# A change to a kernel

A Trainium2 kernel in Tile. Each change is traced through the code before it is run; then its result is given, and at the end why.

## The inputs

From the reference program:

~~~python
kernel_name = 'mk_gnn_ffn_d1_gnn_r16_0bcf02'
def setup_inputs(seed: int=0):
    np.random.seed(seed)
    _w = jnp.asarray
    def _rec_inputs():
        import jax
        import jax.numpy as jnp
        _gk = jax.random.key(seed)
        x = -0.0002117 + 1 * jax.random.normal(jax.random.fold_in(_gk, 1), (6250, 256), jnp.float32)
        _s = jax.random.randint(jax.random.fold_in(_gk, 2), (50000,), 0, 6250, jnp.int32)
        _d = jax.random.randint(jax.random.fold_in(_gk, 3), (50000,), 0, 6250, jnp.int32)
        _loop = jnp.arange(6250, dtype=jnp.int32)
        src = jnp.concatenate([_s, _d, _loop])
        dst = jnp.concatenate([_d, _s, _loop])
        _o = jnp.argsort(dst, stable=True)
        src = src[_o]
        dst = dst[_o]
        return (x, src, dst)
    x, src, dst = _rec_inputs()
    def _L0_gnn_setup():
        import jax, jax.numpy as jnp
        import numpy as np
        N_NODES = 6250
        N_EDGES = 100000
        IN_FEATS = 256
        OUT_FEATS = 256
        key = jax.random.key(seed)
        k1, k2, k3, k4, k5, k6 = jax.random.split(key, 6)
        h = jax.random.normal(k1, (N_NODES, IN_FEATS), dtype=jnp.float32)
        norm = jax.random.uniform(k2, (N_NODES, 1), dtype=jnp.float32)
        W = jax.random.normal(k3, (OUT_FEATS, IN_FEATS), dtype=jnp.float32) * (1.0 / np.sqrt(IN_FEATS))
        b = jax.random.normal(k4, (OUT_FEATS,), dtype=jnp.float32) * 0.01
        src = jax.random.randint(k5, (N_EDGES,), 0, N_NODES, dtype=jnp.int32)
        dst = jax.random.randint(k6, (N_EDGES,), 0, N_NODES, dtype=jnp.int32)
        return {'h': h, 'norm': norm, 'W': W, 'b': b, 'src': src, 'dst': dst}
    _L0_gnn_all = _L0_gnn_setup()
    _L0_gnn_in = {k: v for k, v in _L0_gnn_all.items() if k in ('W', 'b')}
    del _L0_gnn_all
    def _L0_ffn_setup():
        import jax, jax.numpy as jnp
        import numpy as np
        B, S, D, H, E, K = (8, 512, 256, 1024, 8, 2)
        key = jax.random.key(seed)
        ks = jax.random.split(key, 7)
        s_in = 1.0 / np.sqrt(D)
        s_hid = 1.0 / np.sqrt(H)
        return {'x': jax.random.normal(ks[0], (B, S, D), dtype=jnp.float32), 'Wg': jax.random.uniform(ks[1], (E, D), jnp.float32, -s_in, s_in), 'bg': jax.random.uniform(ks[2], (E,), jnp.float32, -s_in, s_in), 'W1': jax.random.uniform(ks[3], (E, H, D), jnp.float32, -s_in, s_in), 'b1': jax.random.uniform(ks[4], (E, H), jnp.float32, -s_in, s_in), 'W2': jax.random.uniform(ks[5], (E, D, H), jnp.float32, -s_hid, s_hid), 'b2': jax.random.uniform(ks[6], (E, D), jnp.float32, -s_hid, s_hid)}
    _L0_ffn_all = _L0_ffn_setup()
    _L0_ffn_in = {k: v for k, v in _L0_ffn_all.items() if k in ('Wg', 'bg', 'W1', 'b1', 'W2', 'b2')}
    del _L0_ffn_all
    return {'x': x, 'src': src, 'dst': dst, 'L0_gnn_W': _L0_gnn_in['W'], 'L0_gnn_b': _L0_gnn_in['b'], 'L0_ffn_Wg': _L0_ffn_in['Wg'], 'L0_ffn_bg': _L0_ffn_in['bg'], 'L0_ffn_W1': _L0_ffn_in['W1'], 'L0_ffn_b1': _L0_ffn_in['b1'], 'L0_ffn_W2': _L0_ffn_in['W2'], 'L0_ffn_b2': _L0_ffn_in['b2']}
~~~

## The kernel

This version passes the check below. Parts that the changes do not touch are left out, as marked.

~~~python
from contextlib import ExitStack
import concourse.bass as bass
import concourse.tile as tile
from concourse import mybir
from concourse._compat import with_exitstack
F32 = mybir.dt.float32
BF16 = mybir.dt.bfloat16
F16 = mybir.dt.float16
I32 = mybir.dt.int32
U32 = mybir.dt.uint32
SP = mybir.EngineType.SP
ACT = mybir.EngineType.Activation
AF = mybir.ActivationFunctionType
OP = mybir.AluOpType
PSUM = bass.MemoryType.PSUM
DRAM = bass.MemoryType.DRAM
P = 128
N = 6250
NT = 49
NP = NT * P
LAST = N - (NT - 1) * P
D = 256
E = 106250
NC = 831
PADS = NC * P - E
# ... lines 26 to 39 left out
UP = 2.0 ** 8
# ... lines 41 to 43 left out
HC = 64
GROUP = 7
SETS = ((0, 2), (2, 5), (5, 7))
SHIFT = 1.0 / 16
DONE = ((41, 30), (43, 32), (44, 33), (45, 35), (46, 37), (47, 39), (48, 40), (49, 41), (50, 43), (51, 44),
# ... lines 49 to 55 left out
def windows():
    spans = []
    for c in range(NC):
# ... lines 59 to 63 left out
        spans.append((lo // P, hi // P))
    return spans
SPANS = windows()
assert all(b - a <= 1 for a, b in SPANS)
FIRST = [min(c for c in range(NC) if SPANS[c][0] <= t <= SPANS[c][1]) for t in range(NT)]
FINAL = [max(c for c in range(NC) if SPANS[c][0] <= t <= SPANS[c][1]) for t in range(NT)]
class Shared:
    pass
def root(nc, pool, y, v, shape):
    r = pool.tile(shape, F32, name="rs")
    nc.scalar.activation(r, v, AF.Sqrt)
    nc.vector.reciprocal(y, r)
    s = pool.tile(shape, F32, name="rs2")
    nc.vector.tensor_mul(s, y, y)
    nc.vector.tensor_mul(s, s, v)
    nc.vector.tensor_scalar(s, s, -0.5, 1.5, op0=OP.mult, op1=OP.add)
    nc.vector.tensor_mul(y, y, s)
def root_of_column(nc, pool, v):
    half = pool.tile([P, 1], I32, name="rh")
    nc.vector.tensor_scalar(half, v.bitcast(I32), 1, None, op0=OP.arith_shift_right)
    y = pool.tile([P, 1], I32, name="ry")
    nc.vector.tensor_scalar(y, half, -1.0, float(0x5f3759df), op0=OP.mult, op1=OP.add)
    y = y.bitcast(F32)
    vh = pool.tile([P, 1], F32, name="rv")
    nc.vector.tensor_scalar(vh, v, -0.5, None, op0=OP.mult)
    s = pool.tile([P, 1], F32, name="rs")
    for _ in range(3):
        nc.vector.tensor_scalar(s, y, y, vh, op0=OP.mult, op1=OP.mult)
        nc.vector.tensor_scalar(y, s, 1.5, y, op0=OP.add, op1=OP.mult)
    return y
@with_exitstack
def in_order(ctx: ExitStack, tc: tile.TileContext, g: Shared):
    nc = tc.nc
    dram = ctx.enter_context(tc.tile_pool(name="fdram", bufs=1, space=DRAM))
    table = dram.tile([NP, 2 * D], F16, name="ftable")
    hq = dram.tile([QR + 2 * P, D], F32, name="fhq")
    yq = dram.tile([P + STEPS * FT, D], F32, name="fyq")
    with (tc.manual_schedule(), tc.tile_pool(name="fdeg", bufs=2) as deg,
          tc.tile_pool(name="fdegp", bufs=1, space=PSUM) as degp):
        zero = deg.tile([P, FT * D // P], F32, name="zero", bufs=1)
        nc.gpsimd.memset(zero, 0.0)
        for e in range(NE):
            nc.gpsimd.dma_start(hq[e * CAP:e * CAP + FT, :].rearrange("(p a) d -> p (a d)", p=P), zero)
        nc.gpsimd.dma_start(yq[0:P, :], zero[:, :D])
        rel = deg.tile([P, NC], I32, name="rel", bufs=1)
        nc.vector.tensor_copy(rel, g.rel)
        part = deg.tile([P, NC], I32, name="part", bufs=1)
        nc.vector.tensor_scalar(part, rel, 4, None, op0=OP.arith_shift_right)
        hi = deg.tile([P, NC], BF16, name="hi", bufs=1)
        nc.vector.tensor_copy(hi, part)
        part2 = deg.tile([P, NC], I32, name="part2", bufs=1)
        nc.vector.tensor_scalar(part2, rel, 15, None, op0=OP.bitwise_and)
        lo = deg.tile([P, NC], BF16, name="lo", bufs=1)
        nc.vector.tensor_copy(lo, part2)
        sixteen = deg.tile([P, 16, HC], BF16, name="sixteen", bufs=1)
        nc.vector.tensor_copy(sixteen, g.col_b[:, :16].unsqueeze(2).to_broadcast([P, 16, HC]))
        blank = deg.tile([P, GROUP * 8], BF16, name="blank", bufs=1)
        nc.vector.memset(blank, 0.0)
        fold = deg.tile([16, 8, P], F32, name="fold", bufs=1)
        st = deg.tile([P, NT, 6], F32, name="st", bufs=1)
        seen = 0
        counts = {}
        c16 = deg.tile([16, NT, 8], F32, name="c16", bufs=1)
        cut = deg.tile([P, 2, NT], F32, name="cut", bufs=1)
        def look(n):
            nonlocal seen
            for t in range(seen, min(seen + n, NT)):
                nc.vector.bn_stats(st[:, t, :], g.xr[:, t, :])
            seen = min(seen + n, NT)
        def tally(c0, n):
            ol = deg.tile([P, 16, HC], BF16, name="ol")
            nc.vector.tensor_tensor(ol[:, :, :n], sixteen[:, :, :n],
                                    lo[:, None, c0:c0 + n].to_broadcast([P, 16, n]), op=OP.is_equal)
            oh = deg.tile([P, 16, HC], BF16, name="oh")
            nc.vector.tensor_tensor(oh[:, :, :n], sixteen[:, :, :n],
                                    hi[:, None, c0:c0 + n].to_broadcast([P, 16, n]), op=OP.is_equal)
            for i in range(n):
                a, b = SPANS[c0 + i]
                parts = [(a, b)] if a // GROUP == b // GROUP else [(a, a), (b, b)]
                for u, v in parts:
                    k = u // GROUP
                    if k not in counts:
                        counts[k] = degp.tile([16, GROUP * 8], F32, name="count", bufs=2)
                        nc.tensor.matmul(counts[k], blank[:, 0:16], blank, start=True, stop=False)
                    nc.tensor.matmul(counts[k][:, (u - k * GROUP) * 8:(v + 1 - k * GROUP) * 8],
                                     ol[:, :, i], oh[:, (u - a) * 8:(v - a + 1) * 8, i],
                                     start=False, stop=(c0 + i == FINAL[k * GROUP + GROUP - 1]))
# ... lines 151 to 187 stand in the diff
            for i in range(GROUP):
                t = k * GROUP + i
                nc.scalar.activation(hf[k][:, i, :], g.xr[:, t, :], AF.Identity, bias=cut[:, 1, t:t + 1],
                                     scale=cut[:, 0, t:t + 1])
        def split(k):
            tab[k] = deg.tile([P, GROUP, 2 * D], F16, name="tab", bufs=3)
            nc.vector.tensor_copy(tab[k][:, :, 0:D], hf[k])
            nc.vector.tensor_sub(hf[k], hf[k], tab[k][:, :, 0:D])
        def stored(k):
# ... lines 197 to 240 stand in the diff
    psp = ctx.enter_context(tc.tile_pool(name="fpsp", bufs=2, space=PSUM))
    gw = keep.tile([P, 2, D], F32, name="gw")
    nc.sync.dma_start(gw, g.gW.rearrange("(k p) o -> p k o", p=P))
    gbs = keep.tile([P, D], F32, name="gbs")
    nc.sync.dma_start(gbs, g.gb.to_broadcast([P, D]))
    wg = keep.tile([P, 2, NE], F32, name="wg")
    nc.scalar.dma_start(wg, g.Wg.rearrange("(k p) e -> p k e", p=P))
    bgs = keep.tile([P, NE], F32, name="bgs")
    nc.scalar.dma_start(bgs, g.bg.to_broadcast([P, NE]))
    below = keep.tile([P, P], BF16, name="below")
    nc.vector.tensor_scalar(below, g.jp, 0.0, None, op0=OP.is_gt)
    every = keep.tile([P, P], BF16, name="every")
    nc.vector.memset(every, 1.0)
    pos = keep.tile([P, NT, 2], F32, name="pos")
    nc.vector.memset(pos, -1.0)
    at = keep.tile([P, NT, 2], F32, name="at")
    nc.vector.memset(at, float(LATER))
    bounds = keep.tile([P, NT, 2], F32, name="bounds")
    t0 = 0
    for step, t1 in DONE:
        nc.vector.memset(bounds[:, t0:t1, :], float(P + (step + 1) * FT))
        t0 = t1
    prob = keep.tile([P, NT, 2], F32, name="prob")
    rowat = keep.tile([P, NT, 2], I32, name="rowat")
    head = keep.tile([P, NE], F32, name="head")
    nc.vector.tensor_scalar(head, g.col_f[:, :NE], float(CAP), None, op0=OP.mult)
    filled = keep.tile([P, NE], F32, name="filled")
    nc.vector.tensor_copy(filled, head)
    taken = keep.tile([P, NE], F32, name="taken")
    nc.vector.tensor_copy(taken, head)
    valid = keep.tile([P, 1], F32, name="valid")
    nc.vector.tensor_scalar(valid, g.pid, float(LAST), None, op0=OP.is_lt)
    dump = keep.tile([P, 2], F32, name="dump")
    nc.vector.memset(dump[:, 0:1], float(QR))
    nc.vector.memset(dump[:, 1:2], float(QR + P))
    nc.vector.tensor_scalar(dump, dump, g.pid, None, op0=OP.add)
    none = keep.tile([P, 1], F32, name="none")
    nc.vector.tensor_scalar(none, valid, -1.0, 1.0, op0=OP.mult, op1=OP.add)
    nc.vector.tensor_scalar(dump, dump, none, None, op0=OP.mult)
    zero = keep.tile([P, FT * D // P], F32, name="zero")
    nc.gpsimd.memset(zero, 0.0)
    rowp = tc.tile_pool(name="frow", bufs=ROWS)
    rows, masks, sums = {}, {}, {}
    h2s, cnts, sels, tops, places, ixs = {}, {}, {}, {}, {}, {}
    scatters = []
    reads, writes = [], []
    last_pool = None
    def after(ins, others, why):
        for o in others:
            tc.add_manual_dep(ins.ins, o.ins.name,
                              mybir.DependencyInfo(mybir.DependencyClass.Sync, mybir.DependencyReason.DATA), reason=why)
    def free_order(ins, others, why):
        for o in others:
            tc.declare_no_dep(ins.ins, o.ins, reason=why)
    def gather(c):
        nonlocal last_pool
        rows[c] = rowpool.tile([P, 2 * D], F16, name="rows")
        last_pool = nc.gpsimd.indirect_dma_start(
            out=rows[c], out_offset=None, in_=table[:, :],
            in_offset=bass.IndirectOffsetOnAxis(ap=g.src[:, c:c + 1], axis=0))
    def mask(c):
        m = SPANS[c][1] - SPANS[c][0] + 1
        masks[c] = work.tile([P, 2 * P], F16, name="mask", bufs=MASKS + 3)
        nc.vector.tensor_scalar(masks[c][:, :m * P], g.col_b[:, :m * P], g.rel[:, c:c + 1], None, op0=OP.is_equal)
    def add_up(c):
        a, b = SPANS[c]
        for t in range(a, b + 1):
            if c == FIRST[t]:
                sums[t] = psp.tile([P, 2 * D], F32, name="ps")
            nc.tensor.matmul(sums[t], masks[c][:, (t - a) * P:(t - a + 1) * P], rows[c],
                             start=(c == FIRST[t]), stop=(c == FINAL[t]))
        del masks[c], rows[c]
    def centre():
        part = keep.tile([P, P], F32, name="part")
        nc.vector.memset(part, 1.0 / D)
        pm = psp.tile([P, D], F32, name="pt", bufs=1)
        for k in range(2):
            nc.tensor.matmul(pm, part, gw[:, k, :], start=(k == 0), stop=(k == 1))
        nc.vector.scalar_tensor_tensor(gbs, gbs, 1.0 / (D * SHIFT), pm, op0=OP.mult, op1=OP.subtract)
        for k in range(2):
# ... lines 321 to 325 left out
    def join(t):
        ps = sums.pop(t)
# ... lines 328 to 330 left out
    def turn_sum(t):
        pt = psp.tile([P, 2, P], F32, name="pt", bufs=1)
        u = whole.pop(t)
# ... lines 334 to 338 left out
    def linear(t):
        uT = turned_sums.pop(t)
# ... lines 341 to 344 left out
    def residual(t):
        xt = g.xr[:, t, :]
        nc.vector.scalar_tensor_tensor(xt, turned_sums.pop(t), g.norm[:, t:t + 1], xt, op0=OP.mult, op1=OP.add)
        st = work.tile([P, 6], F32, name="st")
        nc.vector.bn_stats(st, xt)
        mv = work.tile([P, 2], F32, name="mv")
        nc.vector.bn_aggr(mv, st)
        v = work.tile([P, 1], F32, name="v")
        nc.vector.tensor_scalar(v, mv[:, 1:2], EPS, None, op0=OP.add)
        rstd = root_of_column(nc, work, v)
        h2s[t] = work.tile([P, D], F32, name="h2", bufs=3)
        nc.vector.tensor_scalar(h2s[t], xt, mv[:, 0:1], rstd, op0=OP.subtract, op1=OP.mult)
# ... lines 357 to 363 left out
    def gate(t):
        hT = sels.pop(t)
# ... lines 366 to 369 left out
    def best(t):
        sc = work.tile([P, NE], F32, name="sc")
        nc.vector.tensor_add(sc, tops.pop(t), bgs)
# ... lines 373 to 381 left out
        if t == NT - 1:
            nc.vector.tensor_scalar(sel, sel, valid, None, op0=OP.mult)
# ... lines 384 to 395 left out
    def send(t):
        sel, both, ex = sels.pop(t)
        pp = places.pop(t)
        pr = prob[:, t, :]
        nc.vector.tensor_scalar(pr[:, 1:2], ex, 1.0, None, op0=OP.add)
        nc.vector.reciprocal(pr[:, 0:1], pr[:, 1:2])
# ... lines 402 to 407 left out
        for j in range(2):
            nc.vector.scalar_tensor_tensor(scr, sel[:, j], 1.0, place, op0=OP.mult, op1=OP.mult,
# ... lines 410 to 416 left out
        nc.vector.tensor_scalar(at[:, t, :], posf, float(LATER), None, op0=OP.add)
        if t == NT - 1:
            nc.vector.tensor_scalar(at[:, t, :], at[:, t, :], valid, None, op0=OP.mult)
    def scatter(t, j):
        nonlocal last_pool
# ... lines 422 to 426 left out
        scatters.append(s)
        last_pool = s
    steps = {}
    def choose(step):
# ... lines 431 to 441 left out
        nc.vector.scalar_tensor_tensor(upto, taken, float(FT), filled, op0=OP.add, op1=OP.min)
        first = work.tile([P, NE], F32, name="first")
        nc.vector.scalar_tensor_tensor(first, upto, -float(FT), head, op0=OP.add, op1=OP.max)
        of = work.tile([P, 3], F32, name="of")
        scr = work.tile([P, NE], F32, name="scr")
        for i, v in enumerate((first, taken, upto)):
            nc.vector.scalar_tensor_tensor(scr, which, 1.0, v, op0=OP.mult, op1=OP.mult, accum_out=of[:, i:i + 1])
        go = work.tile([P, 2], I32, name="go", bufs=4)
        nc.vector.tensor_scalar(go[:, 0:1], lf, float(P), None, op0=OP.mult)
# ... lines 451 to 456 left out
        nc.vector.tensor_scalar(to, of[:, 0:1], -1.0, float(P + step * FT - LATER), op0=OP.mult, op1=OP.add)
        mine = work.tile([P, NT, 2], F32, name="mine")
        nc.vector.tensor_scalar(mine, pos, of[:, 1:2], None, op0=OP.is_ge)
        nc.vector.scalar_tensor_tensor(mine, pos, of[:, 2:3], mine, op0=OP.is_lt, op1=OP.mult)
        nc.vector.scalar_tensor_tensor(at, mine, to, at, op0=OP.mult, op1=OP.add)
# ... lines 462 to 496 left out
    def down(step, i):
# ... lines 498 to 500 left out
            f["py"] = psp.tile([P, D], F32, name="py")
        for b in (2 * (i % 4), 2 * (i % 4) + 1):
            nc.tensor.matmul(f["py"], f["hid"][:, b, a * P:(a + 1) * P], f["w2"][:, b * D:(b + 1) * D],
                             start=(b == 0), stop=(b == HB - 1))
        if i % 4 == 3:
            y = work.tile([P, D], F32, name="y", bufs=4)
            nc.vector.tensor_add(y, f["py"], f["w2"][:, HB * D:])
# ... lines 508 to 510 left out
            writes.append((step, w))
        if i == 7:
            del steps[step]
    tasks = {}
    def plan_at(s, fn, *args):
        tasks.setdefault(s, []).append((fn, args))
    earliest = {}
    for t in range(NT):
        s = FINAL[t] + 1
# ... lines 520 to 536 left out
    all_sent = FINAL[NT - 1] + 1 + 16
# ... lines 538 to 541 left out
    def results(t0, t1, bound):
        nc.vector.scalar_tensor_tensor(rowat[:, t0:t1, :], at[:, t0:t1, :], bound, at[:, t0:t1, :],
                                       op0=OP.is_lt, op1=OP.mult)
    def read_back(pool, where, t, j, upto=STEPS):
# ... lines 546 to 550 left out
        reads.append(r)
        return t, j, yb
    def add_in(t, j, yb):
        nc.vector.scalar_tensor_tensor(g.xr[:, t, :], yb, prob[:, t, j:j + 1], g.xr[:, t, :],
                                       op0=OP.mult, op1=OP.add)
    def store(t0, t1, engine=None):
        engine = engine or nc.scalar
        full = min(t1, NT - 1)
        if full > t0:
            engine.dma_start(g.out[t0 * P:full * P, :].rearrange("(t p) d -> p t d", p=P), g.xr[:, t0:full, :])
        if t1 == NT:
            engine.dma_start(g.out[(NT - 1) * P:N, :], g.xr[:LAST, NT - 1, :])
    def next_piece(s):
        nonlocal cur, turned, done, ready
# ... lines 565 to 568 left out
        if turned == step or (ahead and cur >= (12 if s < NC else 14)):
# ... lines 570 to 584 left out
    with tc.manual_schedule():
        with rowp as rowpool:
# ... lines 587 to 590 left out
            for s in range(NC):
                if s + AHEAD < NC:
                    gather(s + AHEAD)
                if s + MASKS < NC:
                    mask(s + MASKS)
                add_up(s)
                for fn, args in tasks.pop(s, []):
                    fn(*args)
                next_piece(s)
        with tc.tile_pool(name="ftail", bufs=2) as pool:
            s = NC
            pend = []
            plan = list(DONE)
            got = asked = allowed = stored = 0
            latest = 0
            since = {}
            def take():
                nonlocal got, stored
                t, j, yb = pend.pop(0)
                add_in(t, j, yb)
                got += 1
                if got == 2 * stored + 11:
                    store(stored, stored + 4, nc.gpsimd)
                    stored += 4
            while done < USUAL or tasks or len(plan) > 1 or asked < 2 * allowed or pend:
                for fn, args in tasks.pop(s, []):
                    fn(*args)
# ... lines 618 to 631 left out
                if len(plan) > 1 and s > all_sent and done > plan[0][0] and s >= since.get(plan[0][0], 0) + 6 \
                        and asked == 2 * allowed:
                    step, t1 = plan.pop(0)
                    results(allowed, t1, float(P + (step + 1) * FT))
                    allowed = t1
                    latest = step
                if asked < 2 * allowed and s % 4:
                    pend.append(read_back(pool, rowat, asked // 2, asked % 2, latest))
# ... lines 640 to 671 left out
            nc.vector.tensor_reduce(missed, late, op=OP.add, axis=mybir.AxisListType.XY)
# ... lines 673 to 678 left out
            if stored < allowed:
                store(stored, allowed, nc.sync)
# ... lines 681 to 696 left out
def any_order(ctx: ExitStack, tc: tile.TileContext, g: Shared, dstT):
# ... lines 698 to 706 left out
    dst = consts.tile([P, NC], I32, name="dst")
# ... lines 708 to 716 left out
    before = consts.tile([P, P], F32, name="before")
    nc.vector.tensor_scalar(before, jp, 0.0, None, op0=OP.is_lt)
# ... lines 719 to 738 left out
    def rsqrt(pool, y, v, shape):
        root(nc, pool, y, v, shape)
    def layernorm_stats(pool, tiles, n):
        mv = pool.tile([P, n, 2], F32, name="mv")
        for i, t in enumerate(tiles):
            st = pool.tile([P, 6], F32, name="st")
            nc.vector.bn_stats(st, xr[:, t, :])
            nc.vector.bn_aggr(mv[:, i, :], st)
        v = pool.tile([P, n], F32, name="v")
        nc.vector.tensor_scalar(v, mv[:, :, 1], EPS, None, op0=OP.add)
# ... lines 749 to 751 left out
    def normalise(pool, t, i, mv, rstd):
        h = pool.tile([P, D], F32, name="h")
        nc.vector.tensor_scalar(h, xr[:, t, :], mv[:, i, 0:1], rstd[:, i:i + 1],
                                op0=OP.subtract, op1=OP.mult)
        return h
    with (tc.tile_pool(name="adeg", bufs=2) as deg, tc.tile_pool(name="alin", bufs=2) as lin,
          tc.tile_pool(name="adegp", bufs=1, space=PSUM) as degp,
          tc.tile_pool(name="alinp", bufs=2, space=PSUM) as linp):
        zero = deg.tile([P, 10, D], F32, name="zero", bufs=1)
# ... lines 761 to 764 left out
        part = deg.tile([P, NC], I32, name="part", bufs=1)
        hi = deg.tile([P, NC], BF16, name="hi", bufs=1)
        nc.vector.tensor_scalar(part, dst, 7, None, op0=OP.arith_shift_right)
        nc.vector.tensor_copy(hi, part)
        part2 = deg.tile([P, NC], I32, name="part2", bufs=1)
        lo = deg.tile([P, NC], BF16, name="lo", bufs=1)
        nc.vector.tensor_scalar(part2, dst, P - 1, None, op0=OP.bitwise_and)
        nc.vector.tensor_copy(lo, part2)
        count = degp.tile([P, NT], F32, name="count")
        for c0 in range(0, NC, ANY_HC):
            n = min(ANY_HC, NC - c0)
            ol = deg.tile([P, ANY_HC, P], BF16, name="ol")
            nc.vector.tensor_tensor(ol[:, :n, :], col_b[:, None, :].to_broadcast([P, n, P]),
                                    lo[:, c0:c0 + n].unsqueeze(2).to_broadcast([P, n, P]), op=OP.is_equal)
            oh = deg.tile([P, ANY_HC, NT], BF16, name="oh")
            nc.vector.tensor_tensor(oh[:, :n, :], col_b[:, None, :NT].to_broadcast([P, n, NT]),
                                    hi[:, c0:c0 + n].unsqueeze(2).to_broadcast([P, n, NT]), op=OP.is_equal)
            for i in range(n):
                nc.tensor.matmul(count, ol[:, i, :], oh[:, i, :], start=(c0 + i == 0), stop=(c0 + i == NC - 1))
        degs = deg.tile([P, NT], F32, name="degs", bufs=1)
        nc.vector.tensor_scalar(degs, count, 1.0, None, op0=OP.max)
        rsqrt(deg, norm, degs, [P, NT])
        for t0 in range(0, NT, 7):
            mv, rstd = layernorm_stats(lin, range(t0, t0 + 7), 7)
            y = lin.tile([P, 7, D], F32, name="y")
            for i in range(7):
                h = normalise(lin, t0 + i, i, mv, rstd)
# ... lines 792 to 796 left out
                py = linp.tile([P, D], F32, name="py")
# ... lines 798 to 800 left out
                nc.scalar.activation(y[:, i, :], py, AF.Copy, scale=norm[:, t0 + i:t0 + i + 1])
            nc.sync.dma_start(table[t0 * P:(t0 + 7) * P, :].rearrange("(t p) d -> p t d", p=P), y)
    with (tc.tile_pool(name="aedge", bufs=4) as edge,
          tc.tile_pool(name="aedgep", bufs=3, space=PSUM) as edgep):
        dstf = edge.tile([P, NC], F32, name="dstf", bufs=1)
        nc.vector.tensor_copy(dstf, dst)
        rows, same, index = {}, {}, {}
# ... lines 808 to 812 left out
        def compare(c0, n):
            pd = edgep.tile([P, 4, P], F32, name="pd", bufs=2)
            for i in range(n):
                nc.tensor.transpose(pd[:, i, :], dstf[:, c0 + i:c0 + i + 1].to_broadcast([P, P]), ident)
# ... lines 817 to 819 left out
            for i in range(n):
                nc.vector.tensor_scalar(sm[:, i, :], pd[:, i, :], dstf[:, c0 + i:c0 + i + 1], None,
                                        op0=OP.is_equal)
                nc.vector.scalar_tensor_tensor(scr, sm[:, i, :], 1.0, before, op0=OP.mult, op1=OP.mult,
# ... lines 824 to 827 left out
            nc.vector.tensor_scalar(away[:, :n], dstf[:, c0:c0 + n], spare, None, op0=OP.subtract)
            nc.vector.tensor_mul(away[:, :n], away[:, :n], first[:, :n])
            ix = edge.tile([P, 4], I32, name="ix")
            nc.vector.tensor_scalar(ix[:, :n], away[:, :n], spare, None, op0=OP.add)
            for i in range(n):
                same[c0 + i] = sm[:, i, :]
                index[c0 + i] = ix[:, i:i + 1]
        def scatter(c):
            ps = edgep.tile([P, D], F32, name="ps")
            nc.tensor.matmul(ps, same.pop(c), rows.pop(c), start=True, stop=True)
            o = edge.tile([P, D], F32, name="o", bufs=8)
            nc.scalar.activation(o, ps, AF.Copy)
            nc.gpsimd.indirect_dma_start(
                out=sums[c % COPIES][:, :],
                out_offset=bass.IndirectOffsetOnAxis(ap=index.pop(c), axis=0),
                in_=o, in_offset=None, compute_op=OP.add)
# ... lines 844 to 846 left out
        for c in range(NC):
            if c % 4 == 0 and c + 4 < NC:
                compare(c + 4, min(4, NC - c - 4))
            if c + ANY_AHEAD < NC:
# ... lines 851 to 863 left out
    nc.vector.tensor_scalar(first_row, col_f[:, :NE], float(CAP), None, op0=OP.mult)
# ... lines 865 to 871 left out
    nc.vector.tensor_scalar(dump, spare, float(QR - NP), None, op0=OP.add)
# ... lines 873 to 883 left out
    def mix(tiles):
        n, t0 = len(tiles), tiles[0]
        for u in range(0, n, 2):
            m = min(2, n - u)
            ag = [work.tile([P, 2, D], F32, name=f"ag{k}") for k in range(COPIES)]
            for k in range(COPIES):
                nc.sync.dma_start(ag[k][:, :m, :], sums[k][(t0 + u) * P:(t0 + u + m) * P, :]
# ... lines 891 to 893 left out
            for i in range(m):
                t = t0 + u + i
                nc.vector.scalar_tensor_tensor(xr[:, t, :], ag[0][:, i, :], norm[:, t:t + 1], xr[:, t, :],
                                               op0=OP.mult, op1=OP.add)
# ... lines 898 to 900 left out
        for i, t in enumerate(tiles):
            nc.vector.tensor_scalar(h2[:, i, :], xr[:, t, :], mv[:, i, 0:1], rstd[:, i:i + 1],
                                    op0=OP.subtract, op1=OP.mult)
# ... lines 904 to 922 left out
        pr = prob[:, t0:t0 + n, :]
        nc.vector.tensor_scalar(pr[:, :, 1], ex, 1.0, None, op0=OP.add)
        nc.vector.reciprocal(pr[:, :, 0], pr[:, :, 1])
# ... lines 926 to 930 left out
        if tiles[-1] == NT - 1:
            nc.vector.tensor_scalar(sel[:, :, n - 1, :], sel[:, :, n - 1, :], valid, None, op0=OP.mult)
# ... lines 933 to 943 left out
        for i in range(n):
            for j in range(2):
                nc.vector.scalar_tensor_tensor(scr, sel[:, j, i, :], 1.0, place[:, i, :], op0=OP.mult, op1=OP.mult,
                                               accum_out=posf[:, i, j:j + 1])
        if tiles[-1] == NT - 1:
            nc.vector.tensor_scalar(posf[:, n - 1, :], posf[:, n - 1, :], dump, None, op0=OP.add)
# ... lines 950 to 953 left out
        nc.vector.tensor_copy(block[:, t0:t0 + n, :], part)
        part2 = work.tile([P, n, 2], I32, name="part2")
        nc.vector.tensor_scalar(part2, posi, FT - 1, None, op0=OP.bitwise_and)
        nc.vector.tensor_copy(within[:, t0:t0 + n, :], part2)
# ... lines 958 to 964 left out
    def choose(step):
# ... lines 966 to 977 left out
        nc.vector.scalar_tensor_tensor(scr, which, 1.0, taken, op0=OP.mult, op1=OP.mult, accum_out=rowf)
        nc.vector.scalar_tensor_tensor(taken, which, float(FT), taken, op0=OP.mult, op1=OP.add)
        go = work.tile([P, 2], I32, name="go")
        nc.vector.tensor_scalar(go[:, 0:1], lf, float(P), None, op0=OP.mult)
        nc.vector.tensor_copy(go[:, 1:2], rowf)
        if step:
            bk = work.tile([P, 1], F32, name="bk")
            nc.vector.tensor_scalar(bk, rowf, 1.0 / FT, None, op0=OP.mult)
            mine = work.tile([P, NT, 2], F32, name="mine")
            nc.vector.tensor_scalar(mine, block, bk, float(step * FT), op0=OP.is_equal, op1=OP.mult)
# ... lines 988 to 1018 left out
            py = ffnp.tile([P, D], F32, name="py")
# ... lines 1020 to 1028 left out
    def advance(upto):
        nonlocal pending, done, started
        while done < upto:
            while started < min(upto, done + 2):
                fetched.append(fetch(started))
                started += 1
            f = fetched.pop(0)
# ... lines 1036 to 1040 left out
    for k, tiles in enumerate(groups):
# ... lines 1042 to 1047 left out
    for k, tiles in enumerate(groups):
        for t in tiles:
            for j in range(2):
# ... lines 1051 to 1056 left out
                nc.vector.scalar_tensor_tensor(xr[:, t, :], yb, prob[:, t, j:j + 1], xr[:, t, :],
                                               op0=OP.mult, op1=OP.add)
        t0, t1 = tiles[0], tiles[-1] + 1
        full = min(t1, NT - 1)
        if full > t0:
            nc.sync.dma_start(out[t0 * P:full * P, :].rearrange("(t p) d -> p t d", p=P), xr[:, t0:full, :])
        if t1 == NT:
            nc.sync.dma_start(out[(NT - 1) * P:N, :], xr[:LAST, NT - 1, :])
@with_exitstack
def gnn_ffn(ctx: ExitStack, tc: tile.TileContext, x, srcT, dstT, low, high, gW, gb, Wg, bg, W1, W2, out):
# ... lines 1067 to 1070 left out
    g.rel = consts.tile([P, NC], F32, name="rel")
    g.src = consts.tile([P, NC], I32, name="src")
# ... lines 1073 to 1089 left out
    with (tc.tile_pool(name="look", bufs=1) as look, tc.tile_pool(name="lookp", bufs=1, space=PSUM) as lookp):
        dst = look.tile([P, NC], I32, name="dst")
        nc.sync.dma_start(dst, dstT)
        lo = look.tile([P, NC], F32, name="lo")
        nc.scalar.dma_start(lo, low)
        hi = look.tile([P, NC], F32, name="hi")
        nc.scalar.dma_start(hi, high)
        nc.sync.dma_start(g.src, srcT)
        for t in range(0, NT, GROUP):
            full = min(GROUP, NT - 1 - t)
# ... lines 1100 to 1102 left out
        dstf = look.tile([P, NC], F32, name="dstf")
        nc.vector.tensor_copy(dstf, dst)
        nc.vector.tensor_sub(g.rel, dstf, lo)
        over = look.tile([P, NC], F32, name="over")
        nc.vector.tensor_tensor(over, g.rel, hi, op=OP.is_gt)
        outside = look.tile([P, 1], F32, name="outside")
        nc.vector.scalar_tensor_tensor(over, g.rel, 0.0, over, op0=OP.is_lt, op1=OP.add, accum_out=outside)
        ones = look.tile([P, 1], F32, name="ones")
# ... lines 1111 to 1120 left out
def kernel(x, src, dst, L0_gnn_W, L0_gnn_b, L0_ffn_Wg, L0_ffn_bg, L0_ffn_W1, L0_ffn_b1, L0_ffn_W2, L0_ffn_b2):
# ... lines 1122 to 1124 left out
    def edges(v, pad):
        return np.ascontiguousarray(np.concatenate([np.asarray(v), pad]).reshape(NC, P).T)
# ... lines 1127 to 1130 left out
    arrays = {
# ... lines 1132 to 1135 left out
        "high": every_part([(b - a + 1) * P - 1 if c < NC - 1 else NP for c, (a, b) in enumerate(SPANS)]),
# ... lines 1137 to 1148 left out
    args = [nc.dram_tensor(f"in_{n}", a.shape, mybir.dt.from_np(a.dtype), kind="ExternalInput").ap()
            for n, a in arrays.items()]
    args.append(nc.dram_tensor("out", (N, D), F32, kind="ExternalOutput").ap())
# ... lines 1152 to 1155 left out
~~~

## The check

Each version is built for the chip and then run in the instruction-level simulator with its race detector on. The run must end, and the outputs must be finite and agree with the reference within bounds. A version can fail by a data race, a semaphore race, a deadlock, NaN or inf, wrong values, a read of memory that it has not written, or a refusal by the build. The simulator fills memory that was never written with NaN and refuses most reads of bytes that still belong to an earlier tile. Tile gives a tile its slot at its first write; tiles of one tag take their slots in the order in which the code first writes them, while other ready work may be reordered; a deadlock over slots is found when the kernel is built. The race detector takes semaphore waits and drains, with what follows from them, as order. Queue order serves between TensorE's matmuls and transposes, except in the row-tile case below; on another engine it does not order a compute instruction's write after an earlier compute instruction's read, whatever the distance. It also counts as data races, when nothing orders them, two engines on one PSUM bank and 32-partition quadrant, reads included; two matmuls from different row tiles of one tiling mode into one bank and quadrant; and two Pool instructions in which different Q7 cores both read or both write the same 16 partitions, the cores being counted from each operand's start partition. A wait on an engine's compute instruction covers its earlier compute instructions. Most reads of SBUF or PSUM bytes last written under another tensor's name are refused, padding included.

## Change 1, to the kernel above

~~~diff
--- before.py
+++ after.py
@@ -151,37 +151,43 @@
         def counted(k):
             nc.vector.tensor_copy(c16[:, k * GROUP:(k + 1) * GROUP, :],
                                   counts.pop(k).rearrange("l (t h) -> l t h", h=8))
+        pds, cols = {}, {}
         def degrees(k0, k1):
             t0, t1 = k0 * GROUP, k1 * GROUP
-            pd = degp.tile([P, t1 - t0], F32, name="pd")
+            pds[k0] = degp.tile([P, t1 - t0], F32, name="pd")
             for h in range(8):
-                nc.tensor.matmul(pd, fold[:, h, :], c16[:, t0:t1, h], start=(h == 0), stop=(h == 7))
-            dg = deg.tile([P, t1 - t0], F32, name="dg")
-            nc.vector.tensor_scalar(dg, pd, 1.0, None, op0=OP.max)
-            return dg
-        def columns(k0, k1, dg):
+                nc.tensor.matmul(pds[k0], fold[:, h, :], c16[:, t0:t1, h], start=(h == 0), stop=(h == 7))
+        def moments(k0, k1):
             t0, t1 = k0 * GROUP, k1 * GROUP
             n = t1 - t0
-            me, mo = st[:, t0:t1, 1], st[:, t0:t1, 4]
-            ve, vo = st[:, t0:t1, 2], st[:, t0:t1, 5]
+            v = deg.tile([P, 2, n], F32, name="v")
+            nc.vector.tensor_scalar(v[:, 1], pds.pop(k0), 1.0, None, op0=OP.max)
             mean = deg.tile([P, n], F32, name="mean")
-            nc.vector.tensor_add(mean, me, mo)
+            nc.vector.tensor_add(mean, st[:, t0:t1, 1], st[:, t0:t1, 4])
             nc.vector.tensor_scalar(mean, mean, 0.5, None, op0=OP.mult)
-            v = deg.tile([P, 2, n], F32, name="v")
-            nc.vector.tensor_sub(v[:, 0], me, mean)
-            nc.vector.tensor_mul(v[:, 0], v[:, 0], v[:, 0])
-            nc.vector.tensor_add(v[:, 1], ve, vo)
-            nc.vector.scalar_tensor_tensor(v[:, 0], v[:, 1], 1.0 / D, v[:, 0], op0=OP.mult, op1=OP.add)
+            apart = deg.tile([P, n], F32, name="apart")
+            nc.vector.tensor_sub(apart, st[:, t0:t1, 1], mean)
+            nc.vector.tensor_mul(apart, apart, apart)
+            nc.vector.tensor_add(v[:, 0], st[:, t0:t1, 2], st[:, t0:t1, 5])
+            nc.vector.scalar_tensor_tensor(v[:, 0], v[:, 0], 1.0 / D, apart, op0=OP.mult, op1=OP.add)
             nc.vector.tensor_scalar(v[:, 0], v[:, 0], EPS, None, op0=OP.add)
-            nc.vector.tensor_copy(v[:, 1], dg)
-            rt = deg.tile([P, 2, n], F32, name="rt")
-            root(nc, deg, rt, v, [P, 2, n])
+            r = deg.tile([P, 2, n], F32, name="rs")
+            nc.scalar.activation(r, v, AF.Sqrt)
+            cols[k0] = mean, v, r
+        def columns(k0, k1):
+            t0, t1 = k0 * GROUP, k1 * GROUP
+            mean, v, r = cols.pop(k0)
+            rt = deg.tile([P, 2, t1 - t0], F32, name="rt")
+            nc.vector.reciprocal(rt, r)
+            nc.vector.tensor_mul(r, rt, rt)
+            nc.vector.tensor_mul(r, r, v)
+            nc.vector.tensor_scalar(r, r, -0.5, 1.5, op0=OP.mult, op1=OP.add)
+            nc.vector.tensor_mul(rt, rt, r)
+            times, plus = cut[:, 0, t0:t1], cut[:, 1, t0:t1]
+            nc.vector.scalar_tensor_tensor(times, rt[:, 0], UP, rt[:, 1], op0=OP.mult, op1=OP.mult)
+            nc.vector.tensor_mul(mean, mean, times)
+            nc.vector.scalar_tensor_tensor(plus, rt[:, 1], UP * SHIFT, mean, op0=OP.mult, op1=OP.subtract)
             nc.vector.tensor_scalar(g.norm[:, t0:t1], rt[:, 1], 1.0 / UP, None, op0=OP.mult)
-            times, plus = cut[:, 0, t0:t1], cut[:, 1, t0:t1]
-            nc.vector.tensor_mul(mean, mean, rt[:, 0])
-            nc.vector.tensor_scalar(mean, mean, -UP, UP * SHIFT, op0=OP.mult, op1=OP.add)
-            nc.vector.tensor_mul(plus, mean, rt[:, 1])
-            nc.vector.scalar_tensor_tensor(times, rt[:, 0], UP, rt[:, 1], op0=OP.mult, op1=OP.mult)
         hf, tab = {}, {}
         def scaled(k):
             hf[k] = deg.tile([P, GROUP, D], F32, name="hf", bufs=3)
@@ -197,44 +203,33 @@
             nc.scalar.activation(tab[k][:, :, D:2 * D], hf.pop(k), AF.Copy, scale=UP2)
             nc.sync.dma_start(table[k * GROUP * P:(k + 1) * GROUP * P, :].rearrange("(t p) d -> p t d", p=P),
                               tab.pop(k))
-        plan = []
-        batches = [(c0, min(HC, NC - c0)) for c0 in range(0, NC, HC)]
-        tallied = 0
-        sets = list(SETS)
-        dgs = {}
-        for c0, n in batches:
-            tally(c0, n)
+        todo = []
+        counted_to = 0
+        def next_groups():
+            nonlocal counted_to
+            k0, k1 = SETS[counted_to]
+            counted_to += 1
+            for k in range(k0, k1):
+                counted(k)
+            degrees(k0, k1)
+            todo.append(lambda: moments(k0, k1))
+            todo.append(lambda: (columns(k0, k1), scaled(k0)))
+            for k in range(k0, k1):
+                todo.append(lambda k=k: (split(k), k + 1 < k1 and scaled(k + 1), stored(k)))
+        for c0 in range(0, NC, HC):
+            tally(c0, min(HC, NC - c0))
             if c0 == 0:
                 for h in range(8):
                     nc.vector.tensor_scalar(fold[:, h, :], g.jp[0:16, :], float(16 * h), None, op0=OP.is_equal)
             look(4)
-            for fn in plan[:2]:
-                fn()
-            del plan[:2]
-            while tallied < NT // GROUP and FINAL[tallied * GROUP + GROUP - 1] < c0:
-                counted(tallied)
-                tallied += 1
-                if sets and tallied == sets[0][1]:
-                    k0, k1 = sets.pop(0)
-                    look(k1 * GROUP - seen)
-                    columns(k0, k1, degrees(k0, k1))
-                    for k in range(k0, k1):
-                        scaled(k)
-                        plan += [lambda k=k: split(k), lambda k=k: stored(k)]
-        look(NT - seen)
-        for fn in plan[:-2]:
-            fn()
-        del plan[:-2]
-        while tallied < NT // GROUP:
-            counted(tallied)
-            tallied += 1
-        for k0, k1 in sets:
-            columns(k0, k1, degrees(k0, k1))
-            for k in range(k0, k1):
-                scaled(k)
-                plan += [lambda k=k: split(k), lambda k=k: stored(k)]
-        for fn in plan:
-            fn()
+            if todo:
+                todo.pop(0)()
+            if FINAL[SETS[counted_to][1] * GROUP - 1] < c0:
+                next_groups()
+        while counted_to < len(SETS):
+            next_groups()
+        while todo:
+            todo.pop(0)()
     wts = ctx.enter_context(tc.tile_pool(name="fwts", bufs=2))
     keep = ctx.enter_context(tc.tile_pool(name="fkeep", bufs=1))
     work = ctx.enter_context(tc.tile_pool(name="fwork", bufs=2))
~~~

### Trace

1. The diff, hunk by hunk.
   - `degrees`: the PSUM tile `pd` is kept in `pds[k0]`. Its eight matmuls are as before, and the vector `max` moves out.
   - `moments` (new): reads `pds`, `st`; writes `v`, `mean`, `apart`, and an `rs` tile through ScalarE Sqrt; stores `mean`, `v` and the `rs` tile in `cols`.
   - `columns`: finishes the root step, then writes `cut` and `g.norm` with regrouped arithmetic.
   - Driver: `plan`, `tallied` and the extra `look` calls go. `todo` and `next_groups` come in. `counted(k)` now runs for a whole set at a time. One `todo` item is taken per batch.
   - Unchanged around it: `tally` with `counts[k]` in tag `count`, `bufs=2`; `ol` and `oh` from pool `fdeg`, `bufs=2`; the outer `tc.manual_schedule()`.

2. `degrees` and `pd`. Widths are 14, 21 and 14 fp32, each inside one bank. PSUM here holds two `count` banks and one `pd` bank. For set 0 the eight matmuls start at h=0 and stop at h=7; `c16` columns 0:14 were written by `counted(0)` and `counted(1)` just before. `pds.pop(k0)` in `moments` is the only reader and comes before the next set's `degrees`, even for set 2 (traced in step 4). One slot is enough.

3. `moments` and `columns`, arithmetic. `v[:, 1]` gets the clamped degree. `v[:, 0]` gets the sum of the two M2 columns, then times 1/256 plus `apart`, then EPS. All of `v` is written before Sqrt reads it.
   `times` = r0·UP·r1. `mean` becomes mean·times. `plus` = r1·UP·SHIFT − mean·times. The old form was (−mean·r0·UP + UP·SHIFT)·r1, the same value. The Newton step is r = rt²·v, then 1.5 − 0.5r, then rt·r, as `root` did. All operands are fp32, and the only PSUM input is `pd`, read by VectorE alone in a one-input operation. This closes.

4. Batches and `look`. HC=64 and NC=831 give c0 = 0, 64, ..., 768: 13 trips, the last with n=63. Each has `look(4)`, so `seen` is 4, 8, ..., 48, 49. Does a set read unseen `st`?
   The lines filling SPANS are partly left out, but 831 chunks over 49 tiles is about 17 per tile, so FINAL[13] is near 238 plus a margin, FINAL[34] near 595 plus a margin, and FINAL[48] = 830.
   Set 0 is taken at about c0=256 (trip 4), where `seen` is 20; `moments` runs at trip 5 with 24, against 14 needed. Set 1 is taken at about c0=640 (trip 10), `moments` at trip 11 with `seen` 48, against 35 needed. Set 2 follows the loop, with `seen` 49. Every read of `st` is covered. The set-1 `moments` at trip 11 also releases `pd` before set 2's `degrees`.
   `counted_to` reaches 2 in the loop. FINAL[48] < c0 never holds, so no index 3 is used.

5. `todo` order. Set 0 appends moments, columns+scaled(0), and items for k=0 and k=1, taken at trips 5 to 8. Set 1's first two go at trips 11 and 12, the rest after set 2 has been counted. `k0, k1` belong to each `next_groups` call, and `k=k` binds the group. `k + 1 < k1 and scaled(k + 1)` writes `hf[k+1]` before the next item reads it. Each `stored(k)` pops a `tab` just filled. At most two `hf` are live in three slots. This closes.

6. Does delaying `counted` leave the two `count` slots enough? `tally` gives `counts[k]` its slot at the first `nc.tensor.matmul(counts[k], blank[:, 0:16], blank, ...)`, and the slot is released only after `counted(k)`.
   Groups begin near chunks 0, 119, 238, 357, 476, 595 and 714. In the old driver `counted(k)` followed each group: counted(2), with FINAL[20] near 357 plus a margin, ran after the batch at 384, before `counts[4]` appeared in the batch at 448. Two slots served.

7. The new order, first trips. Batches 0 and 64 open `counts[0]` and `counts[1]`. Batch 192 covers chunks 192 to 255 and so opens `counts[2]` near 238, while `counted(0)` is written only after tally(256). The third `count` tile therefore wants a slot whose release stands later in the code. Could the engines still get past this? VectorE's tally(256) needs the `ol` and `oh` slots of batch 128, whose matmuls precede the blocked one. `counted(0)` can then run if per-engine progress is allowed, and PE is freed. This place alone is not certainly fatal.

8. The middle trips. `counts[3]` opens in batch 320 and takes the slot of `counts[1]`, counted with set 0. Both slots now hold groups 2 and 3. `counts[4]` opens near chunk 476, in batch 448, and needs `counted(2)`. That is in set 1, taken only when FINAL[34], near 595 or more, is below c0: no earlier than c0=640.
   PE stops inside batch 448. VectorE goes through tally(512), which reuses the `ol` and `oh` slots of batch 384, already read. Then tally(576) writes `ol` into the slot of batch 448, whose later matmuls stand behind the blocked PE instruction. VectorE waits on PE, and PE waits on `counted(2)`, which stands behind tally(576) and tally(640) on VectorE.
   The wait closes in a cycle: `counts[4]` → `counted(2)` → tally(576) `ol` → batch 448 matmuls → `counts[4]`.

9. Can the cycle be broken? `counted(2)` depends on finished matmuls alone, so moving it ahead on VectorE would do so. The whole block stands in `tc.manual_schedule()`, which points to written order per engine; its exact freedom is not shown. The margin in the omitted `windows` lines cannot help either: a larger margin opens groups earlier and counts them later. Even with zero margin, set 1 ends past chunk 590 while group 4 starts near 476, more than one batch apart. The sets of three groups (2, 3, 4) all have to be open at once in two slots.

10. Weighing. The arithmetic, `st` coverage, `pd`, `hf` and closure bindings all close. The `count` tag does not: set (2, 5) holds three accumulators until its end, with two slots, and `ol` recycling shuts the last way round in written order. The forecast is a slot deadlock, found at the build; the remaining doubt is whether the scheduler may hoist `counted(2)`.

Verdict before the run: it deadlocks (chance of passing: 7 in 100).

### Result

The version deadlocked.

~~~text
DeadlockException: Deadlock detected!
Tile count_788 (needed by I-789, InstMatmult from kernel.py::147) is waiting for a slot of tag 'count' (without tag= or offset=, a tile's tag is its name) of pool 'fdegp' (bufs=2); all of that tag's slots are held by count_452, count_610.
Tile ol_934 (needed by I-935, InstTensorTensor from kernel.py::135) is waiting for a slot of tag 'ol' (without tag= or offset=, a tile's tag is its name) of pool 'fdeg' (bufs=2); all of that tag's slots are held by ol_760, ol_857.
If the tiles on a line above must be live at the same time, raise bufs= for their tag or give some of them another tag.
  line 1147, in kernel: with tile.TileContext(nc) as tc:
~~~

## Trying a fix

Step 8 found it: count_788 is `counts[4]` in batch 448, count_452 and count_610 are groups 2 and 3, and ol_934 is batch 576 behind batches 448 and 512. Set (2, 5) plus group 5, opened before set 1 is counted, needs four slots.

~~~diff
--- before.py
+++ after.py
@@ -144,5 +144,5 @@
                     k = u // GROUP
                     if k not in counts:
-                        counts[k] = degp.tile([16, GROUP * 8], F32, name="count", bufs=2)
+                        counts[k] = degp.tile([16, GROUP * 8], F32, name="count", bufs=4)
                         nc.tensor.matmul(counts[k], blank[:, 0:16], blank, start=True, stop=False)
                     nc.tensor.matmul(counts[k][:, (u - k * GROUP) * 8:(v + 1 - k * GROUP) * 8],
~~~

Groups 0 to 3 take four slots, and groups 4 and 5 take those of 0 and 1, counted with set 0. Group 6 opens likely in batch 704, after `counted(2)` is written, so no cycle remains. PSUM rises to five banks in `fdegp`, within eight unless an unseen outer pool is large. Sets, `todo` and arithmetic stay as the change wrote them. A wrong value hidden by the deadlock is the remaining doubt. Chance of passing: 90 in 100.

The patched version passed the check.

The run confirms that four slots let the build finish and that the values agree; nothing was run on a chip. The patch cures the fault for the check and keeps the change whole, at two more PSUM banks in `fdegp`. "needs four slots" is too strong: with three, group 5 would wait in batch 576, which tally(640) and `counted(2)` can pass. The batches named for the tiles rest partly on left-out `windows` lines.

## Why change 1 failed

The rule that decides is that a slot returns only after its tile's last use. The check's rules do not spell it out; the message bears it out, since it lists both slots as held by tiles whose copy-outs stand later in the code. Before the change the loop `while tallied < NT // GROUP and FINAL[tallied * GROUP + GROUP - 1] < c0` protected these lines: it copied group 2 out after batch 384, before group 4 opened, so the same two slots served.

On a chip. The build stops while the instructions are being ordered, so no program exists and nothing reaches a chip.

The trace in hindsight. The forecast was right, and step 8 decided it. These numbers hold when recounted: 13 batches with the last n=63; `seen` 24 at trip 5 and 48 at trip 11; set 1 at c0=640 or later. Step 7 rightly left the batch at 192 as not fatal.

Steps 4, 6 and 8 placed FINAL and the group starts by an average of about 17 chunks per tile, because the `windows` lines are partly left out; the id gaps agree with them. Step 9 left open whether `counted(2)` might be hoisted under `tc.manual_schedule()`. The deadlock settles that it was not. The patched version leaves `counted(2)` where it was written and passes, which fits a shortage of slots as the cause.

To carry over. When a change postpones the copy-out of accumulators from one per group to one per set, count for each set how many are open before its first copy, those of a later set included, compare with `bufs` of their tag, and check whether the copy stands behind another recycled tile that the blocked engine must release.
